# A change to a kernel

A Trainium2 kernel in raw Bass. Each change is traced through the code before it is run; then its result is given, and at the end why.

## The inputs

From the reference program:

~~~python
kernel_name = 'mk_seq_preln_d1_jaxref_r8_e99c20'
~~~

The reference program's inputs, by name, type and shape:

~~~text
L0_attn_hidden_size: float32 [2, 1024, 512]
L0_attn_Wq_c: float32 [192, 512]
L0_attn_bq_c: float32 [192]
L0_attn_Wq_up: float32 [6144, 192]
L0_attn_bq_up: float32 [6144]
L0_attn_Wkv_c: float32 [128, 512]
L0_attn_bkv_c: float32 [128]
L0_attn_Wkv_up: float32 [8192, 64]
L0_attn_bkv_up: float32 [8192]
L0_attn_Wo: float32 [512, 128]
L0_attn_bo: float32 [512]
L0_ffn_k0: bool [512, 512]
L0_ffn_s0: float32 []
L0_ffn_k1: bool [512, 512]
L0_ffn_s1: float32 []
L0_ffn_k2: bool [512, 512]
L0_ffn_s2: float32 []
~~~

## The kernel

This version passes the check below. Parts that the changes do not touch are left out, as marked.

~~~python
from contextlib import ExitStack
from functools import partial
import numpy as np
import concourse.bass as bass
from concourse import mybir
F32 = mybir.dt.float32
F32R = mybir.dt.float32r
F16 = mybir.dt.float16
U8 = mybir.dt.uint8
I32 = mybir.dt.int32
ACT = mybir.ActivationFunctionType
ALU = mybir.AluOpType
AX = mybir.AxisListType
ds = bass.ds
P = 128
NH = 32
NOPE, ROPE, VH = 128, 64, 128
QHEAD = NOPE + ROPE
QL, KVL = 192, 64
QB = QL - P
HID = 512
KT = HID // P
BATCH, SEQ = 2, 1024
TOK = BATCH * SEQ
TT = TOK // P
BLK = 512
NB = TOK // BLK
UN = BLK // P
KEYT = SEQ // P
NG = NB * NH
EPS = 1e-5
SCALE = float(1.0 / np.sqrt(QHEAD))
EXC = round(HID * 0.8)
INH = float(np.float32(-0.8 / (1.0 - 0.8)))
R_WK = QL
R_BK = R_WK + KVL
R_BQ = R_BK + 1
R_QR = R_BQ + 1
R_N = R_QR + 2 * ROPE
HG = 4
LIFT = float(12 * np.log(2.0))
NORM_MAX = 23.0
TINY = 1e-30
def f32(ap):
    return ap.bitcast(F32)
def prepare(nc, dram, keep):
    with ExitStack() as ctx:
        sb = lambda n, s, d=F32: ctx.enter_context(nc.sbuf_tensor(n, s, d))
        ps = lambda n: ctx.enter_context(nc.psum_tensor(n, [P, 512], F32))
        sem = lambda n: ctx.enter_context(nc.semaphore(n))
        raw = [sb(f"raw{i}", [P, HG, R_N]) for i in range(2)]
        full = sb("w_full", [P, HG, 2, P])
        split = [sb(f"w_split{i}", [P, HG, 3, P], F32R) for i in range(2)]
        wcA, wcB, bqk, bqr = (sb(n, [P, NH]) for n in ("wcA", "wcB", "bqk", "bqr"))
        wcAH, wcAL, wcBHL = (sb(n, [P, NH], F32R) for n in ("wcAH", "wcAL", "wcBHL"))
        scales = sb("scales", [P, HG, 2, ROPE])
        x_all = sb("x_all", [P, TT, HID])
        xn, xnH, xnL = keep["x0"], sb("xnH", [P, KT, BLK], F32R), sb("xnL", [P, KT, BLK], F32R)
# ... lines 59 to 65 left out
        junk = [sb(f"squares{i}", [P, HG, P]) for i in range(2)]
# ... lines 67 to 76 left out
        raw_in = [sem(f"raw_in{i}") for i in range(2)]
        split_out = [sem(f"split_out{i}") for i in range(2)]
        x_half = sem("x_half")
        bias_in, w_in, x_in, absorbed, emptied, rope_done, half_done, split_done, const = (
            sem(n) for n in ("bias_in", "w_in", "x_in", "absorbed", "emptied", "rope_done", "half_done", "split_done", "const"))
        stats, std_done, rstd_done, xn_ready, xn_used, xnH_ready, xnL_ready, wlH_ready, wlL_ready = (
            sem(n) for n in ("stats_p", "std_done", "rstd_done", "xn_ready", "xn_used", "xnH_ready", "xnL_ready",
                             "wlH_ready", "wlL_ready"))
# ... lines 85 to 88 left out
        qbound_done, q_step, reach_done, term_turned, top_spread, squared, wsum_clear, roots_out, c_ready = (
            sem(n) for n in ("qbound_done", "q_step", "reach_done", "term_turned", "top_spread", "squared", "wsum_clear",
                             "roots_out", "c_ready"))
# ... lines 92 to 94 left out
        W = 66
        B0 = UN * KVL
        REACH, TERM, TOP = 3, 6, 7
# ... lines 98 to 101 left out
        def turns(eng, head, turn):
            head(0)
            with eng.Fori(0, NB - 1) as n:
                turn(n, n + 1)
            turn(NB - 1, None)
        @block.gpsimd
        def _(pool):
            for free in (emptied, proj_out, latent_low, n_out, split_done, xn_used, xnL_ready, xnL_ready, *split_out):
                pool.sem_inc(free, 1)
            nc.gpsimd.memset(ident[:], 0.0).then_inc(const, 1)
            nc.gpsimd.memset(ones[:], 1.0).then_inc(const, 1)
            nc.gpsimd.memset(eps[:], EPS).then_inc(const, 1)
            nc.gpsimd.memset(scales[:], SCALE).then_inc(const, 1)
            nc.gpsimd.memset(ones_all[:], 1.0).then_inc(const, 1)
            pool.sem_inc(squared, 1)
            pool.wait_ge(const, 5)
            nc.gpsimd.affine_select(out=ident[:], in_=ident[:], compare_op=ALU.not_equal, fill=1.0, base=0,
                                    pattern=[[-1, P]], channel_multiplier=1).then_inc(const, 1)
            pool.wait_ge(wlH_ready, 1)
            pool.wait_ge(xn_ready, UN)
            for j in range(3):
                c = slice(j * P, (j + 1) * P)
                nc.gpsimd.tensor_tensor(wlL[:, :, c], wl[:, :, c], f32(wlH[:, :, c]), ALU.subtract).then_inc(wlL_ready, 1)
            def scale_rope(n, i):
                pool.wait_ge(raw_in[i], 16 * n + 16)
                pool.wait_ge(split_done, 2 * n + i + 1)
                nc.gpsimd.tensor_tensor(full[:, :, :, KVL:P], raw[i][:, :, R_QR:R_N].rearrange("p h (s c) -> p h s c", s=2),
                                        scales[:], ALU.mult).then_inc(rope_done, 1)
            def low_latents(n, which):
                tok = ds(n * BLK, BLK)
                for j in which:
                    src, rows, part = ((kvf, P, "kvT"), (qaf, P, "qa"), (qbf, P, "qb"))[j]
                    pool.wait_ge(proj_out, 3 * n + j + 2)
                    high = keep[part + "H"][0:rows, tok]
                    nc.gpsimd.tensor_tensor(keep[part + "L"][0:rows, tok], src[0:rows, :], high if j == 0 else f32(high),
                                            ALU.subtract).then_inc(latent_low, 1)
            nc.gpsimd.memset(wsum[:], 0.0).then_inc(wsum_clear, 1)
            nc.gpsimd.memset(f32(split[1][:, :, 0, :]), 0.0).then_inc(wsum_clear, 1)
            nc.gpsimd.memset(f32(split[1][0:QB, :, 2, :]), 0.0).then_inc(wsum_clear, 1)
            with pool.Fori(0, NB - 1) as n:
                scale_rope(n, 0)
                low_latents(n, range(3))
                scale_rope(n, 1)
            scale_rope(NB - 1, 0)
            low_latents(NB - 1, (0,))
            scale_rope(NB - 1, 1)
            low_latents(NB - 1, (1, 2))
        @block.sync
        def _(sp):
            def load(g, i):
                sp.dma_start(raw[i][:], dram["raw"][g].rearrange("p (h c) -> p h c", h=HG)).then_inc(raw_in[i], 16)
            def load_x(n):
                sp.wait_ge(x_in, 16 * n)
                sp.dma_start(x_all[:, UN * n:UN * (n + 1), :],
                             dram["x"][n * BLK:(n + 1) * BLK, :].rearrange("(t p) d -> p t d", p=P)).then_inc(x_in, 16)
            def store(g, i):
                sp.dma_start(dram["weff"][g].rearrange("h p c -> p h c"),
                             f32(split[i][:].rearrange("p h t c -> p h (t c)"))).then_inc(split_out[i], 16)
            for half, loaded in enumerate((x_half, x_in)):
                sp.dma_start(x_all[:, 2 * half:2 * half + 2, :],
                             dram["x"][2 * half * P:2 * (half + 1) * P, :].rearrange("(t p) d -> p t d", p=P)).then_inc(loaded, 16)
            sp.dma_start(wl[:], dram["wlT"].rearrange("(k p) c -> p k c", p=P)).then_inc(w_in, 16)
            sp.dma_start(pb[:], dram["pb"]).then_inc(w_in, 16)
            load_x(1)
            load(0, 0)
            load(1, 1)
            sp.dma_start(bqr[P - ROPE:P, :], dram["bqrT"]).then_inc(bias_in, 16)
            load_x(2)
            load_x(3)
            with sp.Fori(0, groups // 2 - 1) as g2:
                for i in range(2):
                    sp.wait_ge(half_done, 4 * g2 + 2 * i + 1)
                    load(2 * g2 + i + 2, i)
                    sp.wait_ge(split_done, 2 * g2 + i + 2)
                    store(2 * g2 + i, i)
            for i in range(2):
                sp.wait_ge(split_done, groups + i)
                store(groups - 2 + i, i)
            for i in range(2):
                sp.wait_ge(split_out[i], 16 * (groups // 2) + 1)
            for i in range(2):
                sp.dma_start(f32(keep["weff"][i][:].rearrange("p t c -> p (t c)")),
                             dram["weff_h"][i]).then_inc(keep["weff_in"][i], 16)
        @block.tensor
        def _(pe):
# ... lines 187 to 225 left out
            def turn(n, nxt):
                if nxt is None:
                    project(n, (0,))
                    pe.wait_ge(wabs_ready, 3)
                    for c in (1, 2):
                        for k in range(KT):
                            last = mm(psT[0][:, c - 1:c], wabs[:, k, c * P:(c + 1) * P], ones[:], start=(k == 0),
                                      stop=(k == KT - 1))
                    last.then_inc(qbound_done, 1)
                    absorb(n, 0)
                    project(n, (1,))
                    absorb(n, 1)
                    project(n, (2,))
                else:
                    project(n, range(3))
                    turned(nxt, (0, 1))
                    absorb(n, 0)
                pe.wait_ge(n_out, n + 1)
                pe.wait_ge(proj_out, 3 * n + 2)
                if nxt is not None:
                    turned(nxt, (2, 3))
                turn_back(n)
                if nxt is not None:
                    absorb(n, 1)
# ... lines 250 to 278 left out
        def _(act):
# ... lines 280 to 298 left out
            def head(n):
# ... lines 300 to 306 left out
                read_turned(n, range(UN))
                nc.scalar.activation(wabs[:, :, P:3 * P], wl[:, :, P:3 * P], ACT.Square).then_inc(wabs_ready, 1)
                act.wait_ge(wsum_clear, 3)
            def squares(g, i):
                act.wait_ge(split_done, g + 2)
                act.wait_ge(squared, 2 * g + 3)
                nc.scalar.activation(junk[0][:], f32(split[i][:, :, 0, :]), ACT.Square,
                                     accum_out=wsum[:, 0, ds(g + 1, 1)]).then_inc(squared, 1)
                nc.scalar.activation(junk[1][0:QB], f32(split[i][0:QB, :, 2, :]), ACT.Square,
                                     accum_out=wsum[0:QB, 1, ds(g + 1, 1)]).then_inc(squared, 1)
            def read_projected(n, which):
                tok = ds(n * BLK, BLK)
                for j in which:
                    out, src, hi = ((kvf, psA, "kvTH"), (qaf, psB, "qaH"), (qbf, psC, "qbH"))[j]
                    act.wait_ge(proj_done, 3 * n + j + 1)
                    if j == 0:
                        act.wait_ge(k_scaled, 1)
                    factor, bias = (scale[:, 0:1], kbias[:, 0:1]) if j == 0 else (1.0, pb[:, j:j + 1])
                    nc.scalar.activation(out[:], src[:], ACT.Identity, bias=bias, scale=factor)
                    nc.scalar.activation(keep[hi][:, tok], src[:], ACT.Identity, bias=bias, scale=factor).then_inc(proj_out, 1)
            def turn(n, nxt):
                if nxt is not None:
                    deviation(nxt)
                act.wait_ge(n_out, n + 1)
                act.wait_ge(latent_low, 3 * n + 1)
                if nxt is not None:
                    read_projected(n, range(3))
                    read_turned(nxt, (0, 1))
                    read_absorbed(n, 0)
                    squares(2 * n - 1, 1)
                    read_turned(nxt, (2, 3))
                    read_absorbed(n, 1)
                    squares(2 * n, 0)
                else:
                    read_projected(n, (0,))
                    read_absorbed(n, 0)
                    squares(2 * n - 1, 1)
                    read_projected(n, (1,))
                    read_absorbed(n, 1)
                    squares(2 * n, 0)
                    read_projected(n, (2,))
                    squares(2 * n + 1, 1)
# ... lines 349 to 359 left out
        def _(dve):
# ... lines 361 to 386 left out
            def split_absorbed(n, i):
# ... lines 388 to 390 left out
                v.scalar_tensor_tensor(out=bqk[:, heads], in0=raw[i][:, :, R_BK], scalar=SCALE,
                                       in1=raw[i][:, :, R_BQ], op0=ALU.mult, op1=ALU.mult)
                dve.wait_ge(rope_done, g + 1)
                dve.wait_ge(emptied, g + 2)
                dve.wait_ge(split_out[i], 16 * n + 1)
                dve.wait_ge(squared, 2 * g + 1)
                high, low = split[i][:, :, 0, :], split[i][:, :, 1, :]
                v.tensor_copy(high, full[:, :, 0, :]).then_inc(half_done, 1)
                v.tensor_copy(split[i][0:QB, :, 2, :], full[0:QB, :, 1, :]).then_inc(half_done, 1)
                dve.wait_ge(half_done, 2 * g + 1)
                v.tensor_tensor(low, full[:, :, 0, :], f32(high), ALU.subtract)
                dve.wait_ge(half_done, 2 * g + 2)
                v.tensor_tensor(split[i][QB:P, :, 2, :], full[0:QB, :, 1, :], f32(split[i][0:QB, :, 2, :]),
                                ALU.subtract).then_inc(split_done, 1)
            def scales_of_latents():
                dve.wait_ge(bound_done, 1)
                dve.wait_ge(wabs_ready, 2)
# ... lines 408 to 462 left out
            def turn(n, nxt):
                if nxt is not None:
                    norm(nxt)
                if nxt is not None:
                    low_turned(nxt, (0, 1))
                split_absorbed(n, 0)
                if nxt is not None:
                    low_turned(nxt, (2, 3))
                split_absorbed(n, 1)
                if nxt is None:
                    dve.wait_ge(qbound_done, 1)
                    v.tensor_copy(rooted[:, 0:2], psT[0][:, 0:2]).then_inc(q_step, 1)
                    dve.wait_ge(emptied, groups + 1)
                    v.tensor_copy(wcAH[:], wcA[:]).then_inc(wc_high, 1)
                    v.tensor_copy(wcBHL[0:QB, :], wcB[0:QB, :]).then_inc(wc_high, 1)
                    dve.wait_ge(wc_high, 2)
                    v.tensor_tensor(wcAL[:], wcA[:], f32(wcAH[:]), ALU.subtract)
                    v.tensor_tensor(wcBHL[QB:P, :], wcB[0:QB, :], f32(wcBHL[0:QB, :]), ALU.subtract).then_inc(wc_ready, 1)
                dve.wait_ge(n_done, n + 1)
                four = psN[:, 0:UN * KVL].rearrange("p (u c) -> p u c", u=UN)
                kvn = keep["kvn"][:, ds(UN * n, UN), :]
                v.tensor_copy(kvn[:, :, 0:KVL], four).then_inc(n_high, 1)
                dve.wait_ge(n_high, n + 1)
                v.tensor_tensor(kvn[:, :, KVL:P], four, kvn[:, :, 0:KVL], ALU.subtract).then_inc(n_out, 1)
# ... lines 487 to 490 left out
            v.tensor_copy(keep["c_all"][:].rearrange("p (n h u) -> p n u h", n=NB, h=NH),
                          psA[:].rearrange("p (n u h) -> p n u h", n=NB, h=NH)).then_inc(c_ready, 1)
            dve.wait_ge(c_ready, 1)
            v.scalar_tensor_tensor(out=keep["c_lift"][:], in0=keep["c_all"][:], scalar=LIFT, in1=keep["c_all"][:],
                                   op0=ALU.add, op1=ALU.subtract)
SLOTS = 3
def attention(nc, dram, keep):
    with ExitStack() as ctx:
        sb = lambda n, s, d=F32: ctx.enter_context(nc.sbuf_tensor(n, s, d))
        sem = lambda n: ctx.enter_context(nc.semaphore(n))
        weff, weff_in = keep["weff"], keep["weff_in"]
        wv = [sb(f"wv{i}", [P, VH]) for i in range(2)]
        wvH, wvL = keep["wvH"], keep["wvL"]
        qef = [sb(f"qef{i}", [P, BLK]) for i in range(2)]
        qeH = [sb(f"qeH{i}", [P, BLK], F16) for i in range(3)]
        qeL = [sb(f"qeL{i}", [P, BLK], F16) for i in range(3)]
        halves = [sb(f"halves{i}", [P, 2, SEQ], F16) for i in range(UN)]
        PT = [sb(f"PT{i}", [P, 2 * KEYT, BLK], F16) for i in range(2)]
        prob0 = sb("prob0", [P, SEQ])
        wvs = sb("wv_scaled", [KVL, VH])
        onorm, onormH, onormL = (keep[n] for n in ("onorm", "onormH", "onormL"))
        row = [sb(f"recip_row{i}", [P, BLK]) for i in range(2)]
        mx, shift, rs, recip = (sb(n, [P, 2 * UN]) for n in ("mx", "shift", "rs", "recip"))
        row1, one2, sized = sb("row1", [P, KT, 2]), sb("one2", [P, 2]), sb("sized", [P, 2])
        bv, ones = sb("bv", [NH, VH]), sb("ones_row", [NH, BLK])
        unit = sb("unit_tile", [P, VH])
        S = ctx.enter_context(nc.psum_tensor("S", [P, SLOTS, SEQ], F32))
        O = ctx.enter_context(nc.psum_tensor("O", [P, BLK], F32))
        V = ctx.enter_context(nc.psum_tensor("V", [P, BLK], F32))
        wv_in = [sem(f"wv_in{i}") for i in range(2)]
        turned = [sem(f"turned{i}") for i in range(UN)]
        weff_next = [sem(f"weff_next{i}") for i in range(2)]
        names = ("bv_in", "ones_set", "scores_ready", "max_ready", "shift_ready", "probs_ready",
                 "high_out", "low_out", "low0_out", "recip_ready", "row_filled", "pv_done", "onorm_ready", "wv_done", "vsum_out",
                 "wv_split", "onorm_high", "onorm_low", "ffn_in", "row_ready", "bo_added", "projected0", "summed0",
                 "stats0", "std0_done", "rstd0_done", "sign_ready", "q_filled", "q_high", "q_copied", "q_low", "row_out")
        (bv_in, ones_set, scores_ready, max_ready, shift_ready, probs_ready, high_out, low_out, low0_out,
         recip_ready, row_filled, pv_done, onorm_ready, wv_done, vsum_out,
         wv_split, onorm_high, onorm_low, ffn_in, row_ready, bo_added, projected0, summed0,
         stats0, std0_done, rstd0_done, sign_ready, q_filled, q_high, q_copied, q_low, row_out) = (sem(n) for n in names)
        ident = keep["ident"]
        projection = [V[:]] * (UN - 1) + [S[:, 0, 0:BLK]]
        block = ctx.enter_context(nc.Block())
        def steps(eng, body, after=2):
            for g in range(NG):
                body(g, g // NH, g % NH, g % 2)
            for g in range(NG, NG + after):
                body(g, NB, g - NG, g % 2)
        def exists(g):
            return 0 <= g < NG
        def lows(t):
            return (UN - 1) * (t // UN) + t % UN
        def turns(g, par):
            return g // 2 + 1
        @block.sync
        def _(sp):
            sp.dma_start(bv[:], dram["bv"]).then_inc(bv_in, 16)
            sp.dma_start(keep["x0"][:], dram["x"][0:BLK, :].rearrange("(t p) d -> p t d", p=P)).then_inc(ffn_in, 16)
            sp.dma_start(keep["wo"][:], dram["woT"]).then_inc(ffn_in, 16)
            sp.dma_start(keep["bo"][:], dram["bo"].partition_broadcast(P)).then_inc(ffn_in, 16)
            for j in range(3):
                sp.dma_start(keep["flags"][:, j], dram[f"k{j}"].rearrange("(k p) n -> p k n", p=P)).then_inc(ffn_in, 16)
                sp.dma_start(keep["sc"][:, j:j + 1], dram[f"s{j}"].partition_broadcast(P)).then_inc(ffn_in, 16)
            def turn(g, u, par):
                if u:
                    sp.wait_ge(low_out, lows(UN * g + u))
                else:
                    sp.wait_ge(low0_out, g + 1)
                sp.dma_start(PT[par][:, :, u * P:(u + 1) * P], halves[u][:].rearrange("p t s -> p (t s)"),
                             transpose=True).then_inc(turned[u], 16)
            def body(g, b, h, par):
                if exists(g):
                    if g >= 2:
                        sp.wait_ge(pv_done, g - 1)
                    for u in range(UN):
                        turn(g, u, par)
            steps(sp, body, after=0)
        @block.gpsimd
        def _(pool):
            copied = sem("wv_copied")
            nc.gpsimd.memset(ones[:], 1.0).then_inc(ones_set, 1)
            nc.gpsimd.memset(unit[:], 1.0).then_inc(ones_set, 1)
            pool.wait_ge(ones_set, 2)
            nc.gpsimd.tensor_scalar(unit[:], unit[:], keep["inv"][:], None, ALU.mult).then_inc(ones_set, 1)
            pool.wait_ge(ones_set, 3)
            row, row2 = keep["row"], keep["row2"]
# ... lines 577 to 598 left out
            def biased(t):
                nc.gpsimd.tensor_tensor(keep["x0"][:, t, :], keep["x0"][:, t, :], keep["bo"][:], ALU.add).then_inc(bo_added, 1)
            ahead = {20 + t: partial(biased, t) for t in range(UN)} | {28: rows, 36: signed_rows}
            ahead |= {40 + 2 * (KT * j + k): partial(weights, j, k) for j in range(3) for k in range(KT)}
            def split_q(k):
                pool.wait_ge(q_copied, k + 1)
                nc.gpsimd.tensor_copy(qeH[k % 3][:], qef[k % 2][:]).then_inc(q_high, 1)
                pool.wait_ge(q_high, k + 1)
                nc.gpsimd.tensor_tensor(qeL[k % 3][:], qef[k % 2][:], qeH[k % 3][:], ALU.subtract).then_inc(q_low, 1)
            def load_weights(k):
                pool.wait_ge(q_filled, k - 1)
                pool.dma_start(f32(weff[k % 2][:].rearrange("p t c -> p (t c)")),
                               dram["weff_h"][k % NH]).then_inc(weff_next[k % 2], 16)
            load_weights(2)
            split_q(0)
            split_q(1)
            def body(g, b, h, par):
                if exists(g - 2) and exists(g - 1):
                    pool.wait_ge(onorm_ready, g - 1)
                    if g >= 3:
                        pool.wait_ge(wv_done, g - 2)
                    nc.gpsimd.tensor_copy(onormH[:], onorm[:]).then_inc(onorm_high, 1)
                    pool.wait_ge(onorm_high, g - 1)
                    nc.gpsimd.tensor_tensor(onormL[:], onorm[0:KVL, :], f32(onormH[0:KVL, :]), ALU.subtract).then_inc(onorm_low, 1)
                if exists(g):
                    pool.wait_ge(high_out, UN * g + 1)
                    nc.gpsimd.tensor_tensor(halves[0][:, 1, :], prob0[:], halves[0][:, 0, :], ALU.subtract).then_inc(low0_out, 1)
                    if g >= 2:
                        pool.wait_ge(wv_split, g - 1)
                    pool.dma_start(wv[par][:], dram["wv"][h]).then_inc(wv_in[par], 16)
                if exists(g + 3):
                    load_weights(g + 3)
                if exists(g - 1):
                    i = 1 - par
                    if g >= 3:
                        pool.wait_ge(wv_done, g - 2)
                    pool.wait_ge(wv_in[i], 16 * turns(g - 1, i))
                    nc.gpsimd.tensor_tensor(wvH[i][:], wv[i][:], unit[:], ALU.mult).then_inc(copied, 1)
                    nc.gpsimd.tensor_tensor(wvs[:], wv[i][0:KVL, :], unit[0:KVL, :], ALU.mult).then_inc(copied, 1)
                    pool.wait_ge(copied, 2 * g)
                    nc.gpsimd.tensor_tensor(wvL[i][:], wvs[:], f32(wvH[i][0:KVL, :]), ALU.subtract).then_inc(wv_split, 1)
                if exists(g + 2):
                    split_q(g + 2)
                if g in ahead:
                    pool.wait_ge(ffn_in, 16 * 9)
                    ahead[g]()
            steps(pool, body)
        @block.tensor
        def _(pe):
            mm = nc.tensor.matmul
            def project_queries(nxt):
                b, i = nxt // NH, nxt % 2
                if nxt < 2:
                    pe.wait_ge(weff_in[i], 16)
                else:
                    pe.wait_ge(weff_next[i], 16 * (nxt // 2))
                tok = slice(b * BLK, (b + 1) * BLK)
                w = weff[i]
                mm(O[:], w[:, 0, :], keep["qaH"][:, tok], start=True, stop=False)
                mm(O[:], w[:, 0, :], keep["qaL"][:, tok], start=False, stop=False)
                mm(O[:], w[:, 1, :], keep["qaH"][:, tok], start=False, stop=False)
                mm(O[:], w[:, 2, :], keep["qbH"][:, tok], start=False, stop=False)
                mm(O[:], w[:, 2, :], keep["qbL"][:, tok], start=False, stop=True).then_inc(q_filled, 1)
            project_queries(0)
            for _ in range(8):
# ... lines 664 to 755 left out
        def _(act):
            def copy_q(nxt):
                h, i = nxt % NH, nxt % 2
                act.wait_ge(q_filled, nxt + 1)
                if nxt >= 2:
                    act.wait_ge(q_low, nxt - 1)
                bias, factor = keep["beff"][:, h:h + 1], keep["qscale"][:, 0:1]
                nc.scalar.activation(qef[i][:], O[:], ACT.Identity, bias=bias, scale=factor).then_inc(q_copied, 1)
            nc.scalar.activation(rs[:, 0:1], keep["unscale"][:], ACT.Exp)
            copy_q(0)
            copy_q(1)
            def body(g, b, h, par):
                def probabilities(u):
                    return prob0[:] if u == 0 else S[:, (UN * g + u) % SLOTS, :]
                def exp(u):
                    t, col = UN * g + u, par * UN + u
                    act.wait_ge(shift_ready, t + 1)
                    if g and u == 0:
                        act.wait_ge(low0_out, g)
                    nc.scalar.activation(probabilities(u), S[:, t % SLOTS, :], ACT.Exp, bias=shift[:, col:col + 1],
                                         scale=keep["unscale"][:, 0:1],
                                         accum_out=rs[:, col:col + 1]).then_inc(probs_ready, 1)
                def high(u):
                    t = UN * g + u
                    act.wait_ge(probs_ready, t + 1)
                    if g:
                        act.wait_ge(turned[u], 16 * g)
                    nc.scalar.activation(halves[u][:, 0, :], probabilities(u), ACT.Copy).then_inc(high_out, 1)
                def copy_row(out):
                    act.wait_ge(row_filled, g)
                    if g >= 3:
                        act.wait_ge(onorm_ready, g - 2)
                    nc.scalar.activation(row[1 - par][:], out, ACT.Copy).then_inc(row_out, 1)
                if exists(g):
                    for u in range(UN):
                        if u == 3 and exists(g + 2):
                            copy_q(g + 2)
                        exp(u)
                        if u == 3 and exists(g - 1):
                            copy_row(O[:])
                        high(u)
                if g == NG:
                    copy_row(S[:, 2, 0:BLK])
                    act.wait_ge(row_ready, 1)
                    act.wait_ge(stats0, 2 * UN)
                    nc.scalar.activation(keep["std0"][:], keep["mv0"][:, :, 1], ACT.Sqrt,
                                         bias=keep["eps4"][:]).then_inc(std0_done, 1)
            steps(act, body)
        @block.vector
        def _(dve):
# ... lines 806 to 810 left out
            def body(g, b, h, par):
# ... lines 812 to 825 left out
                    v.tensor_tensor(keep["x0"][:, t, :], projection[t], keep["x0"][:, t, :], ALU.add).then_inc(summed0, 1)
# ... lines 827 to 884 left out
                if g == NG:
                    dve.wait_ge(std0_done, 1)
                    v.reciprocal(keep["rstd0"][:], keep["std0"][:]).then_inc(rstd0_done, 1)
                    dve.wait_ge(rstd0_done, 1)
                    for t in range(UN):
                        v.tensor_scalar(keep["xn2"][:, t, :], keep["x0"][:, t, :], keep["mv0"][:, t, 0:1],
                                        keep["rstd0"][:, t:t + 1], ALU.subtract, ALU.mult)
                if g == NG + 1:
                    normalized()
                    dve.wait_ge(wv_done, NG - 1)
                    v.tensor_copy(keep["vsum"][:, (NB - 1) * BLK:NB * BLK], V[:]).then_inc(vsum_out, 1)
            steps(dve, body)
def feed_forward(nc, dram, keep):
    with ExitStack() as ctx:
        sb = lambda n, s, d=F32: ctx.enter_context(nc.sbuf_tensor(n, s, d))
        ps = lambda n: ctx.enter_context(nc.psum_tensor(n, [P, 512], F32))
        sem = lambda n: ctx.enter_context(nc.semaphore(n))
        x0, wo, bo, eps, factor, vsum, xn2 = (keep[n] for n in ("x0", "wo", "bo", "eps4", "factor", "vsum", "xn2"))
        onorm, onormH, onormL = (keep[n] for n in ("onorm", "onormH", "onormL"))
        wvH, wvL = (keep[n][1] for n in ("wvH", "wvL"))
# ... lines 905 to 910 left out
        L = [ps(f"L{i}") for i in range(4)]
        C = [ps(f"C{i}") for i in range(4)]
        x_in = [sem(f"x1_in{n}") for n in range(NB)]
# ... lines 914 to 924 left out
        def _(sp):
            for n in range(1, NB):
                sp.dma_start(x1[:, UN * (n - 1):UN * n, :],
                             dram["x"][n * BLK:(n + 1) * BLK, :].rearrange("(t p) d -> p t d", p=P)).then_inc(x_in[n], 16)
            for n in range(NB - 1):
                sp.wait_ge(y_done, UN * n + UN)
                sp.dma_start(dram["out"][n * BLK:(n + 1) * BLK, :].rearrange("(t p) d -> p t d", p=P),
                             y[n % 2][:]).then_inc(stored[n % 2], 16)
            for t in range(UN):
                sp.wait_ge(y_done, UN * (NB - 1) + t + 1)
                sp.dma_start(dram["out"][(UN * (NB - 1) + t) * P:(UN * (NB - 1) + t + 1) * P, :],
                             y[(NB - 1) % 2][:, t, :]).then_inc(stored[1], 16)
            sp.wait_ge(stored[0], 16 * 2)
            sp.wait_ge(stored[1], 16 * (1 + UN))
        @block.gpsimd
        def _(pool):
            nc.gpsimd.tensor_copy(onormH[:], onorm[:]).then_inc(last_high, 1)
            pool.wait_ge(last_high, 1)
            nc.gpsimd.tensor_tensor(onormL[:], onorm[0:KVL, :], f32(onormH[0:KVL, :]), ALU.subtract).then_inc(last_low, 1)
            for n in range(1, NB):
                pool.wait_ge(x_in[n], 16)
                if n > 1:
                    pool.wait_ge(normed, UN * (n - 1))
                for t in range(UN):
                    nc.gpsimd.tensor_tensor(tokens(n, t), tokens(n, t), bo[:], ALU.add).then_inc(x_bo, 1)
# ... lines 950 to 966 left out
            def turn(n):
                if n:
                    pe.wait_ge(summed, UN * n)
                    pe.wait_ge(normed, UN * n)
                for k in range(KT):
                    for t in range(UN):
                        last = nc.tensor.transpose(C[k][:, t * P:(t + 1) * P], xn2[:, t, k * P:(k + 1) * P], ident[:])
                    last.then_inc(turned, 1)
# ... lines 975 to 1006 left out
        def _(act):
            def deviation(n):
                act.wait_ge(stats, 2 * UN * n)
                nc.scalar.activation(std[:], mv[:, :, 1], ACT.Sqrt, bias=eps[:]).then_inc(std_done, 1)
            def high(n):
                for k in range(KT):
                    act.wait_ge(turned, KT * n + k + 1)
                    if n:
                        act.wait_ge(layers_done, 3 * KT * (n - 1) + KT)
                    nc.scalar.activation(aH[0][:, k, :], C[k][:], ACT.Copy).then_inc(high_in, 1)
            def relu(n, layer):
                for m in range(KT):
                    act.wait_ge(layers_done, 3 * KT * n + layer * KT + m + 1)
                    nc.scalar.activation(aH[layer + 1][:, m, :], L[m][:], ACT.Relu).then_inc(relu_done, 1)
            high(0)
            for n in range(NB):
                relu(n, 0)
                if n + 1 < NB:
                    deviation(n + 1)
                relu(n, 1)
                if n + 1 < NB:
                    high(n + 1)
        @block.vector
        def _(dve):
            v = nc.vector
            def norm(n):
                for t in range(UN):
                    dve.wait_ge(x_bo, UN * (n - 1) + t + 1)
                    dve.wait_ge(projected, UN * (n - 1) + t + 1)
                    v.tensor_tensor(tokens(n, t), C[t][:], tokens(n, t), ALU.add).then_inc(summed, 1)
                for t in range(UN):
                    dve.wait_ge(summed, UN * (n - 1) + t + 1)
                    v.bn_stats(st[:, t, :], tokens(n, t)).then_inc(stats, 1)
                for t in range(UN):
                    dve.wait_ge(stats, 2 * UN * (n - 1) + t + 1)
                    v.bn_aggr(mv[:, t, :], st[:, t, :]).then_inc(stats, 1)
                dve.wait_ge(std_done, n)
                v.reciprocal(rstd[:], std[:]).then_inc(rstd_done, 1)
                dve.wait_ge(rstd_done, n)
                for t in range(UN):
                    v.tensor_scalar(xn2[:, t, :], tokens(n, t), mv[:, t, 0:1], rstd[:, t:t + 1],
                                    ALU.subtract, ALU.mult).then_inc(normed, 1)
            def low(n):
                for k in range(KT):
                    dve.wait_ge(high_in, KT * n + k + 1)
                    v.tensor_tensor(aL[0][:, k, :], C[k][:], aH[0][:, k, :], ALU.subtract).then_inc(split_in, 1)
            def split(n, layer):
                for m in range(KT):
                    dve.wait_ge(relu_done, 2 * KT * n + layer * KT + m + 1)
                    v.scalar_tensor_tensor(out=aL[layer + 1][:, m, :], in0=L[m][:], scalar=0.0, in1=aH[layer + 1][:, m, :],
                                           op0=ALU.max, op1=ALU.subtract).then_inc(split_h, 1)
            low(0)
            for n in range(NB):
                split(n, 0)
                if n == 0:
                    last = vsum[:, (NB - 1) * BLK:NB * BLK]
                    dve.wait_ge(last_out, 1)
                    v.tensor_tensor(last, C[UN - 1][:], last, ALU.add).then_inc(last_added, 1)
                if n + 1 < NB:
                    norm(n + 1)
                split(n, 1)
                if n + 1 < NB:
                    low(n + 1)
                if n > 1:
                    dve.wait_ge(stored[n % 2], 16)
                for t in range(UN):
                    dve.wait_ge(layers_done, 3 * KT * n + 2 * KT + t + 1)
                    v.scalar_tensor_tensor(out=y[n % 2][:, t, :], in0=L[t][:], scalar=factor[:, 0:1], in1=tokens(n, t),
                                           op0=ALU.mult, op1=ALU.add).then_inc(y_done, 1)
def layer(nc, dram):
    with ExitStack() as ctx:
        sb = lambda n, s, d=F32: ctx.enter_context(nc.sbuf_tensor(n, s, d))
        keep = {
            "ident": sb("ident", [P, P]), "vsum": sb("vsum", [P, TOK]), "x0": sb("x0", [P, UN, HID]),
            "wo": sb("wo", [P, HID]), "bo": sb("bo", [P, HID]), "flags": sb("flags", [P, 3, KT, HID], U8),
            "sc": sb("sc", [P, 3]), "row": sb("row", [P, KT]), "row2": sb("row2", [P, KT, 2]), "eps4": sb("eps4", [P, 1]),
            "st0": sb("st0", [P, UN, 6]), "mv0": sb("mv0", [P, UN, 2]), "std0": sb("std0", [P, UN]), "rstd0": sb("rstd0", [P, UN]),
            "weff": [sb(f"weff{i}", [P, 3, P], F32R) for i in range(2)],
            "weff_in": [ctx.enter_context(nc.semaphore(f"weff_in{i}")) for i in range(2)],
            "beff": sb("beff", [P, NH]), "c_all": sb("c_all", [P, NG * UN]), "c_lift": sb("c_lift", [P, NG * UN]),
            "inv": sb("kv_inv", [P, 1]), "qscale": sb("q_scale", [P, 1]), "unscale": sb("unscale", [P, 1]),
# ... lines 1088 to 1097 left out
            "wvH": [sb(f"wvH{i}", [P, VH], F32R) for i in range(2)],
# ... lines 1099 to 1127 left out
def kernel(**inputs):
# ... lines 1129 to 1132 left out
    dram = {n: nc.dram_tensor("in_" + n, v.shape, mybir.dt.from_np(v.dtype), kind="ExternalInput").ap()
            for n, v in arrays.items()}
    dram["out"] = nc.dram_tensor("out", (TOK, HID), F32, kind="ExternalOutput").ap()
    dram["weff"] = nc.dram_tensor("weff_scratch", (NH // HG, HG, P, 3 * P), F32, kind="Internal").ap()
    dram["weff_h"] = dram["weff"].rearrange("g h p c -> (g h) p c")
    layer(nc, dram)
    r = run_bass_kernel_spmd(nc, [{"in_" + n: v for n, v in arrays.items()}], core_ids=[0])
    return r.results[0]["out"].reshape(BATCH, SEQ, HID)
~~~

## The check

Each version is built for the chip and then run in the instruction-level simulator with its race detector on. The run must end, and the outputs must be finite and agree with the reference within bounds. A version can fail by a data race, a semaphore race, a deadlock, NaN or inf, wrong values, a read of memory that it has not written, or a refusal by the build. The simulator fills memory that was never written with NaN and refuses most reads of bytes that still belong to an earlier tile.

## Change 1, to the kernel above

~~~diff
--- before.py
+++ after.py
@@ -50,7 +50,7 @@
         sem = lambda n: ctx.enter_context(nc.semaphore(n))
         raw = [sb(f"raw{i}", [P, HG, R_N]) for i in range(2)]
         full = sb("w_full", [P, HG, 2, P])
-        split = [sb(f"w_split{i}", [P, HG, 3, P], F32R) for i in range(2)]
+        split = [sb(f"w_split{i}", [P, HG, 2, P]) for i in range(2)]
         wcA, wcB, bqk, bqr = (sb(n, [P, NH]) for n in ("wcA", "wcB", "bqk", "bqr"))
         wcAH, wcAL, wcBHL = (sb(n, [P, NH], F32R) for n in ("wcAH", "wcAL", "wcBHL"))
         scales = sb("scales", [P, HG, 2, ROPE])
@@ -77,8 +77,8 @@
         raw_in = [sem(f"raw_in{i}") for i in range(2)]
         split_out = [sem(f"split_out{i}") for i in range(2)]
         x_half = sem("x_half")
-        bias_in, w_in, x_in, absorbed, emptied, rope_done, half_done, split_done, const = (
-            sem(n) for n in ("bias_in", "w_in", "x_in", "absorbed", "emptied", "rope_done", "half_done", "split_done", "const"))
+        bias_in, w_in, x_in, absorbed, emptied, rope_done, split_done, const = (
+            sem(n) for n in ("bias_in", "w_in", "x_in", "absorbed", "emptied", "rope_done", "split_done", "const"))
         stats, std_done, rstd_done, xn_ready, xn_used, xnH_ready, xnL_ready, wlH_ready, wlL_ready = (
             sem(n) for n in ("stats_p", "std_done", "rstd_done", "xn_ready", "xn_used", "xnH_ready", "xnL_ready",
                              "wlH_ready", "wlL_ready"))
@@ -136,8 +136,8 @@
                     nc.gpsimd.tensor_tensor(keep[part + "L"][0:rows, tok], src[0:rows, :], high if j == 0 else f32(high),
                                             ALU.subtract).then_inc(latent_low, 1)
             nc.gpsimd.memset(wsum[:], 0.0).then_inc(wsum_clear, 1)
-            nc.gpsimd.memset(f32(split[1][:, :, 0, :]), 0.0).then_inc(wsum_clear, 1)
-            nc.gpsimd.memset(f32(split[1][0:QB, :, 2, :]), 0.0).then_inc(wsum_clear, 1)
+            nc.gpsimd.memset(split[1][:, :, 0, :], 0.0).then_inc(wsum_clear, 1)
+            nc.gpsimd.memset(split[1][0:QB, :, 1, :], 0.0).then_inc(wsum_clear, 1)
             with pool.Fori(0, NB - 1) as n:
                 scale_rope(n, 0)
                 low_latents(n, range(3))
@@ -156,7 +156,7 @@
                              dram["x"][n * BLK:(n + 1) * BLK, :].rearrange("(t p) d -> p t d", p=P)).then_inc(x_in, 16)
             def store(g, i):
                 sp.dma_start(dram["weff"][g].rearrange("h p c -> p h c"),
-                             f32(split[i][:].rearrange("p h t c -> p h (t c)"))).then_inc(split_out[i], 16)
+                             split[i][:].rearrange("p h t c -> p h (t c)")).then_inc(split_out[i], 16)
             for half, loaded in enumerate((x_half, x_in)):
                 sp.dma_start(x_all[:, 2 * half:2 * half + 2, :],
                              dram["x"][2 * half * P:2 * (half + 1) * P, :].rearrange("(t p) d -> p t d", p=P)).then_inc(loaded, 16)
@@ -170,9 +170,8 @@
             load_x(3)
             with sp.Fori(0, groups // 2 - 1) as g2:
                 for i in range(2):
-                    sp.wait_ge(half_done, 4 * g2 + 2 * i + 1)
+                    sp.wait_ge(split_done, 2 * g2 + i + 2)
                     load(2 * g2 + i + 2, i)
-                    sp.wait_ge(split_done, 2 * g2 + i + 2)
                     store(2 * g2 + i, i)
             for i in range(2):
                 sp.wait_ge(split_done, groups + i)
@@ -180,7 +179,7 @@
             for i in range(2):
                 sp.wait_ge(split_out[i], 16 * (groups // 2) + 1)
             for i in range(2):
-                sp.dma_start(f32(keep["weff"][i][:].rearrange("p t c -> p (t c)")),
+                sp.dma_start(keep["whole"][i][:].rearrange("p t c -> p (t c)"),
                              dram["weff_h"][i]).then_inc(keep["weff_in"][i], 16)
         @block.tensor
         def _(pe):
@@ -310,9 +309,9 @@
             def squares(g, i):
                 act.wait_ge(split_done, g + 2)
                 act.wait_ge(squared, 2 * g + 3)
-                nc.scalar.activation(junk[0][:], f32(split[i][:, :, 0, :]), ACT.Square,
+                nc.scalar.activation(junk[0][:], split[i][:, :, 0, :], ACT.Square,
                                      accum_out=wsum[:, 0, ds(g + 1, 1)]).then_inc(squared, 1)
-                nc.scalar.activation(junk[1][0:QB], f32(split[i][0:QB, :, 2, :]), ACT.Square,
+                nc.scalar.activation(junk[1][0:QB], split[i][0:QB, :, 1, :], ACT.Square,
                                      accum_out=wsum[0:QB, 1, ds(g + 1, 1)]).then_inc(squared, 1)
             def read_projected(n, which):
                 tok = ds(n * BLK, BLK)
@@ -394,14 +393,9 @@
                 dve.wait_ge(emptied, g + 2)
                 dve.wait_ge(split_out[i], 16 * n + 1)
                 dve.wait_ge(squared, 2 * g + 1)
-                high, low = split[i][:, :, 0, :], split[i][:, :, 1, :]
-                v.tensor_copy(high, full[:, :, 0, :]).then_inc(half_done, 1)
-                v.tensor_copy(split[i][0:QB, :, 2, :], full[0:QB, :, 1, :]).then_inc(half_done, 1)
-                dve.wait_ge(half_done, 2 * g + 1)
-                v.tensor_tensor(low, full[:, :, 0, :], f32(high), ALU.subtract)
-                dve.wait_ge(half_done, 2 * g + 2)
-                v.tensor_tensor(split[i][QB:P, :, 2, :], full[0:QB, :, 1, :], f32(split[i][0:QB, :, 2, :]),
-                                ALU.subtract).then_inc(split_done, 1)
+                v.tensor_copy(split[i][:, :, 0, :], full[:, :, 0, :])
+                v.tensor_copy(split[i][0:QB, :, 1, :], full[0:QB, :, 1, :])
+                v.tensor_copy(split[i][QB:P, :, 1, :], full[0:QB, :, 1, :]).then_inc(split_done, 1)
             def scales_of_latents():
                 dve.wait_ge(bound_done, 1)
                 dve.wait_ge(wabs_ready, 2)
@@ -494,19 +488,21 @@
             v.scalar_tensor_tensor(out=keep["c_lift"][:], in0=keep["c_all"][:], scalar=LIFT, in1=keep["c_all"][:],
                                    op0=ALU.add, op1=ALU.subtract)
 SLOTS = 3
+WP = 4
 def attention(nc, dram, keep):
     with ExitStack() as ctx:
         sb = lambda n, s, d=F32: ctx.enter_context(nc.sbuf_tensor(n, s, d))
         sem = lambda n: ctx.enter_context(nc.semaphore(n))
-        weff, weff_in = keep["weff"], keep["weff_in"]
-        wv = [sb(f"wv{i}", [P, VH]) for i in range(2)]
+        whole, weff_in = keep["whole"], keep["weff_in"]
+        weff = [sb(f"weff{i}", [P, 3, P], F32R) for i in range(2)]
+        wv = sb("wv", [P, NH, VH])
         wvH, wvL = keep["wvH"], keep["wvL"]
         qef = [sb(f"qef{i}", [P, BLK]) for i in range(2)]
         qeH = [sb(f"qeH{i}", [P, BLK], F16) for i in range(3)]
         qeL = [sb(f"qeL{i}", [P, BLK], F16) for i in range(3)]
         halves = [sb(f"halves{i}", [P, 2, SEQ], F16) for i in range(UN)]
         PT = [sb(f"PT{i}", [P, 2 * KEYT, BLK], F16) for i in range(2)]
-        prob0 = sb("prob0", [P, SEQ])
+        prob0 = keep["xn2"][:, 0:2, :].rearrange("p t d -> p (t d)")
         wvs = sb("wv_scaled", [KVL, VH])
         onorm, onormH, onormL = (keep[n] for n in ("onorm", "onormH", "onormL"))
         row = [sb(f"recip_row{i}", [P, BLK]) for i in range(2)]
@@ -517,16 +513,16 @@
         S = ctx.enter_context(nc.psum_tensor("S", [P, SLOTS, SEQ], F32))
         O = ctx.enter_context(nc.psum_tensor("O", [P, BLK], F32))
         V = ctx.enter_context(nc.psum_tensor("V", [P, BLK], F32))
-        wv_in = [sem(f"wv_in{i}") for i in range(2)]
+        wv_in = [sem(f"wv_in{i}") for i in range(WP)]
         turned = [sem(f"turned{i}") for i in range(UN)]
         weff_next = [sem(f"weff_next{i}") for i in range(2)]
         names = ("bv_in", "ones_set", "scores_ready", "max_ready", "shift_ready", "probs_ready",
                  "high_out", "low_out", "low0_out", "recip_ready", "row_filled", "pv_done", "onorm_ready", "wv_done", "vsum_out",
-                 "wv_split", "onorm_high", "onorm_low", "ffn_in", "row_ready", "bo_added", "projected0", "summed0",
+                 "wv_split", "weff_high", "weff_split", "onorm_high", "onorm_low", "ffn_in", "row_ready", "bo_added", "projected0", "summed0",
                  "stats0", "std0_done", "rstd0_done", "sign_ready", "q_filled", "q_high", "q_copied", "q_low", "row_out")
         (bv_in, ones_set, scores_ready, max_ready, shift_ready, probs_ready, high_out, low_out, low0_out,
          recip_ready, row_filled, pv_done, onorm_ready, wv_done, vsum_out,
-         wv_split, onorm_high, onorm_low, ffn_in, row_ready, bo_added, projected0, summed0,
+         wv_split, weff_high, weff_split, onorm_high, onorm_low, ffn_in, row_ready, bo_added, projected0, summed0,
          stats0, std0_done, rstd0_done, sign_ready, q_filled, q_high, q_copied, q_low, row_out) = (sem(n) for n in names)
         ident = keep["ident"]
         projection = [V[:]] * (UN - 1) + [S[:, 0, 0:BLK]]
@@ -540,17 +536,16 @@
             return 0 <= g < NG
         def lows(t):
             return (UN - 1) * (t // UN) + t % UN
-        def turns(g, par):
-            return g // 2 + 1
         @block.sync
         def _(sp):
-            sp.dma_start(bv[:], dram["bv"]).then_inc(bv_in, 16)
-            sp.dma_start(keep["x0"][:], dram["x"][0:BLK, :].rearrange("(t p) d -> p t d", p=P)).then_inc(ffn_in, 16)
-            sp.dma_start(keep["wo"][:], dram["woT"]).then_inc(ffn_in, 16)
-            sp.dma_start(keep["bo"][:], dram["bo"].partition_broadcast(P)).then_inc(ffn_in, 16)
-            for j in range(3):
+            def load_values(piece):
+                heads = slice(piece * NH // WP, (piece + 1) * NH // WP)
+                sp.dma_start(wv[:, heads, :], dram["wv"][heads].rearrange("h p c -> p h c")).then_inc(wv_in[piece], 16)
+            def load_layer(j):
                 sp.dma_start(keep["flags"][:, j], dram[f"k{j}"].rearrange("(k p) n -> p k n", p=P)).then_inc(ffn_in, 16)
                 sp.dma_start(keep["sc"][:, j:j + 1], dram[f"s{j}"].partition_broadcast(P)).then_inc(ffn_in, 16)
+            sp.dma_start(bv[:], dram["bv"]).then_inc(bv_in, 16)
+            load_values(0)
             def turn(g, u, par):
                 if u:
                     sp.wait_ge(low_out, lows(UN * g + u))
@@ -564,6 +559,16 @@
                         sp.wait_ge(pv_done, g - 1)
                     for u in range(UN):
                         turn(g, u, par)
+                    if g in (1, 3, 5):
+                        load_values((g + 1) // 2)
+                    if g == 7:
+                        sp.dma_start(keep["x0"][:], dram["x"][0:BLK, :].rearrange("(t p) d -> p t d", p=P)).then_inc(ffn_in, 16)
+                    if g == 9:
+                        sp.dma_start(keep["wo"][:], dram["woT"]).then_inc(ffn_in, 16)
+                    if g == 11:
+                        sp.dma_start(keep["bo"][:], dram["bo"].partition_broadcast(P)).then_inc(ffn_in, 16)
+                    if g in (13, 14, 15):
+                        load_layer(g - 13)
             steps(sp, body, after=0)
         @block.gpsimd
         def _(pool):
@@ -606,12 +611,31 @@
                 pool.wait_ge(q_high, k + 1)
                 nc.gpsimd.tensor_tensor(qeL[k % 3][:], qef[k % 2][:], qeH[k % 3][:], ALU.subtract).then_inc(q_low, 1)
             def load_weights(k):
-                pool.wait_ge(q_filled, k - 1)
-                pool.dma_start(f32(weff[k % 2][:].rearrange("p t c -> p (t c)")),
+                pool.dma_start(whole[k % 2][:].rearrange("p t c -> p (t c)"),
                                dram["weff_h"][k % NH]).then_inc(weff_next[k % 2], 16)
+            def split_weights(k):
+                i = k % 2
+                if k < 2:
+                    pool.wait_ge(weff_in[i], 16)
+                else:
+                    pool.wait_ge(weff_next[i], 16 * (k // 2))
+                    pool.wait_ge(q_filled, k - 1)
+                nc.gpsimd.tensor_copy(weff[i][:, 0, :], whole[i][:, 0, :]).then_inc(weff_high, 1)
+                nc.gpsimd.tensor_copy(weff[i][:, 2, :], whole[i][:, 1, :]).then_inc(weff_high, 1)
+                pool.wait_ge(weff_high, 3 * k + 2)
+                nc.gpsimd.tensor_tensor(weff[i][:, 1, :], whole[i][:, 0, :], f32(weff[i][:, 0, :]), ALU.subtract).then_inc(weff_high, 1)
+                pool.wait_ge(weff_high, 3 * k + 3)
+                nc.gpsimd.tensor_tensor(weff[i][QB:P, 2, :], whole[i][QB:P, 1, :], f32(weff[i][QB:P, 2, :]),
+                                        ALU.subtract).then_inc(weff_split, 1)
+                pool.wait_ge(weff_split, k + 1)
+            split_weights(0)
             load_weights(2)
+            split_weights(1)
+            load_weights(3)
             split_q(0)
             split_q(1)
+            split_weights(2)
+            load_weights(4)
             def body(g, b, h, par):
                 if exists(g - 2) and exists(g - 1):
                     pool.wait_ge(onorm_ready, g - 1)
@@ -622,19 +646,19 @@
                     nc.gpsimd.tensor_tensor(onormL[:], onorm[0:KVL, :], f32(onormH[0:KVL, :]), ALU.subtract).then_inc(onorm_low, 1)
                 if exists(g):
                     pool.wait_ge(high_out, UN * g + 1)
-                    nc.gpsimd.tensor_tensor(halves[0][:, 1, :], prob0[:], halves[0][:, 0, :], ALU.subtract).then_inc(low0_out, 1)
-                    if g >= 2:
-                        pool.wait_ge(wv_split, g - 1)
-                    pool.dma_start(wv[par][:], dram["wv"][h]).then_inc(wv_in[par], 16)
+                    nc.gpsimd.tensor_tensor(halves[0][:, 1, :], prob0, halves[0][:, 0, :], ALU.subtract).then_inc(low0_out, 1)
                 if exists(g + 3):
-                    load_weights(g + 3)
+                    split_weights(g + 3)
+                if exists(g + 5):
+                    load_weights(g + 5)
                 if exists(g - 1):
                     i = 1 - par
                     if g >= 3:
                         pool.wait_ge(wv_done, g - 2)
-                    pool.wait_ge(wv_in[i], 16 * turns(g - 1, i))
-                    nc.gpsimd.tensor_tensor(wvH[i][:], wv[i][:], unit[:], ALU.mult).then_inc(copied, 1)
-                    nc.gpsimd.tensor_tensor(wvs[:], wv[i][0:KVL, :], unit[0:KVL, :], ALU.mult).then_inc(copied, 1)
+                    of = (g - 1) % NH
+                    pool.wait_ge(wv_in[of * WP // NH], 16)
+                    nc.gpsimd.tensor_tensor(wvH[i][:], wv[:, of, :], unit[:], ALU.mult).then_inc(copied, 1)
+                    nc.gpsimd.tensor_tensor(wvs[:], wv[0:KVL, of, :], unit[0:KVL, :], ALU.mult).then_inc(copied, 1)
                     pool.wait_ge(copied, 2 * g)
                     nc.gpsimd.tensor_tensor(wvL[i][:], wvs[:], f32(wvH[i][0:KVL, :]), ALU.subtract).then_inc(wv_split, 1)
                 if exists(g + 2):
@@ -648,10 +672,7 @@
             mm = nc.tensor.matmul
             def project_queries(nxt):
                 b, i = nxt // NH, nxt % 2
-                if nxt < 2:
-                    pe.wait_ge(weff_in[i], 16)
-                else:
-                    pe.wait_ge(weff_next[i], 16 * (nxt // 2))
+                pe.wait_ge(weff_split, nxt + 1)
                 tok = slice(b * BLK, (b + 1) * BLK)
                 w = weff[i]
                 mm(O[:], w[:, 0, :], keep["qaH"][:, tok], start=True, stop=False)
@@ -766,7 +787,7 @@
             copy_q(1)
             def body(g, b, h, par):
                 def probabilities(u):
-                    return prob0[:] if u == 0 else S[:, (UN * g + u) % SLOTS, :]
+                    return prob0 if u == 0 else S[:, (UN * g + u) % SLOTS, :]
                 def exp(u):
                     t, col = UN * g + u, par * UN + u
                     act.wait_ge(shift_ready, t + 1)
@@ -886,6 +907,7 @@
                     dve.wait_ge(std0_done, 1)
                     v.reciprocal(keep["rstd0"][:], keep["std0"][:]).then_inc(rstd0_done, 1)
                     dve.wait_ge(rstd0_done, 1)
+                    dve.wait_ge(low0_out, NG)
                     for t in range(UN):
                         v.tensor_scalar(keep["xn2"][:, t, :], keep["x0"][:, t, :], keep["mv0"][:, t, 0:1],
                                         keep["rstd0"][:, t:t + 1], ALU.subtract, ALU.mult)
@@ -1081,7 +1103,7 @@
             "wo": sb("wo", [P, HID]), "bo": sb("bo", [P, HID]), "flags": sb("flags", [P, 3, KT, HID], U8),
             "sc": sb("sc", [P, 3]), "row": sb("row", [P, KT]), "row2": sb("row2", [P, KT, 2]), "eps4": sb("eps4", [P, 1]),
             "st0": sb("st0", [P, UN, 6]), "mv0": sb("mv0", [P, UN, 2]), "std0": sb("std0", [P, UN]), "rstd0": sb("rstd0", [P, UN]),
-            "weff": [sb(f"weff{i}", [P, 3, P], F32R) for i in range(2)],
+            "whole": [sb(f"weff_whole{i}", [P, 2, P]) for i in range(2)],
             "weff_in": [ctx.enter_context(nc.semaphore(f"weff_in{i}")) for i in range(2)],
             "beff": sb("beff", [P, NH]), "c_all": sb("c_all", [P, NG * UN]), "c_lift": sb("c_lift", [P, NG * UN]),
             "inv": sb("kv_inv", [P, 1]), "qscale": sb("q_scale", [P, 1]), "unscale": sb("unscale", [P, 1]),
@@ -1133,7 +1155,7 @@
     dram = {n: nc.dram_tensor("in_" + n, v.shape, mybir.dt.from_np(v.dtype), kind="ExternalInput").ap()
             for n, v in arrays.items()}
     dram["out"] = nc.dram_tensor("out", (TOK, HID), F32, kind="ExternalOutput").ap()
-    dram["weff"] = nc.dram_tensor("weff_scratch", (NH // HG, HG, P, 3 * P), F32, kind="Internal").ap()
+    dram["weff"] = nc.dram_tensor("weff_scratch", (NH // HG, HG, P, 2 * P), F32, kind="Internal").ap()
     dram["weff_h"] = dram["weff"].rearrange("g h p c -> (g h) p c")
     layer(nc, dram)
     r = run_bass_kernel_spmd(nc, [{"in_" + n: v for n, v in arrays.items()}], core_ids=[0])
~~~

### Trace

1. The hunks in order.
 - Prepare: `split` becomes `[P, HG, 2, P]` F32.
 - `half_done` is removed.
 - The zero memsets of `split[1]` use plane 1 instead of plane 2.
 - `store` drops the cast.
 - SP `load` waits on `split_done`.
 - The last two DMAs fill `keep["whole"]`.
 - `squares` reads planes 0 and 1.
 - `split_absorbed` becomes three copies.
 - Attention: `weff` is local; `wv` holds all heads; `prob0` is a view of `xn2`; `wv_in` has 4 entries; `weff_high` and `weff_split` are new; `turns` goes.
 - SP loads `wv` in pieces and the `ffn_in` inputs at g=7 to 15.
 - Pool gains `split_weights`; `load_weights` loses its `q_filled` wait; the per-head `wv` DMA and its `wv_split` wait go.
 - PE waits on `weff_split`; DVE gains `low0_out >= NG`; `keep` and the DRAM scratch change shape.

2. `split_absorbed`. For g=2n+i, the DVE waits `rope_done >= g+1`, `emptied >= g+2`, `split_out[i] >= 16n+1`, `squared >= 2g+1`, then copies `full[:, :, 0]`, `full[0:QB, :, 1]` twice. Only the third copy increments `split_done`. Is one increment enough for the two earlier copies? The Trainium skill states the VectorE queue is strict FIFO, and a held or drained instruction follows its predecessor's pipe flush, so the last write's completion covers the earlier ones. The three read only `full` and write disjoint parts, so no read-after-write lies between them. The third copy goes from partitions 0-63 to 64-127 with one input, so the two-input quadrant rule does not apply. The removed `half_done` waits served only the subtractions, which are gone.

3. SP `load`. Old wait: `half_done >= 4*g2+2i+1`, that is 2g+1. New: `split_done >= g+2`. Pool seeds `split_done` with 1, so g+2 means split g is complete. At g=0 that is 2, at g=5 (last in the loop, g2=2) it is 7. The raw readers are the `bqk` operation earlier on the DVE, Pool's `scale_rope` (covered by `rope_done`) and absorption on PE (covered by `emptied`, whose increment is in left-out `read_absorbed`). Does the later load close a cycle? Split g needs raw g and store g-2; store g-2 is issued before SP waits for split g. No cycle.

4. Stores and shapes. `split[i]` viewed as `p h (t c)` is [128, 4, 256]; `dram["weff"][g]` as `p h c` is [128, 4, 256]. `weff_h[i]` is [128, 256], and `whole[i]` flattens to 256. SP first waits `split_out[i] >= 16*4+1 = 65`: seed 1 plus four stores with groups 8. The DRAM reads follow the writes.

5. `squares(-1, 1)` reads `split[1][:, :, 0]` and `split[1][0:QB, :, 1]`. Both are zeroed by the changed memsets, and ACT waits `wsum_clear >= 3` in `head`. The lower half of plane 1 is not read before split 1 writes it. Later squares read unrounded values, which only moves a norm bound slightly. The next overwrite of `split[i]` still waits on `squared`.

6. `split_weights`, counts. Each k adds three to `weff_high`: two copies and the plane-1 subtraction. k=0: waits 2, then 3; `weff_split` 1. k=2: waits 8 and 9; k=127: 383 and 384, `weff_split` 128. The subtraction into `weff[i][QB:P, 2, :]` is in place and elementwise, after the copy it reads has been waited for. The operands are SBUF only and start at the same partition, as GpSimd needs. Value: `whole` plane 1 carries the same 64 rows in both halves, so rows 64-127 become B minus rounded B, as before. Plane 1 is A minus rounded A. The results go directly into F32R, so the five matmuls see the same planes.

7. `whole` and `weff` reuse. `load_weights(k+2)` is issued after `split_weights(k)` ends with `pool.wait_ge(weff_split, k+1)`, so all reads of `whole[k%2]` are over. Sequence: split 0, load 2, split 1, load 3, split 2, load 4; body 0: split 3, load 5; body 122: split 125, load 127; body 124: split 127. Waits on `weff_next[i]` are `16*(k//2)`: k=2 and 3 give 16, k=127 gives 1008 with loads 3,5,...,127 numbering 63. One DMA per semaphore is in flight. The write of `weff[k%2]` waits `q_filled >= k-1`, which is the completion of `project_queries(k-2)`, its last reader printed.

8. Deadlock at start and in steady state. `split_weights(0)` waits only on `weff_in`. `split_q(0)` and `split_q(1)` need projections 0 and 1, whose weights are already split. `split_weights(2)` needs `q_filled >= 1`. In body g Pool does split g+3, which needs projection g+1; that projection's weights came in body g-2. The old code put `load_weights(g+3)` with the same `q_filled >= g+2` at the same place, and PE waited for that load, so no dependency moved later than its old Pool position. `body` on PE is left out.

9. The removed `wv_split` wait. `wvs` is rewritten each body and read by `wvL`. Does the removal leave body g's write unordered with body g-1's read on Pool? From g=2 on, body g issues `onormH` and waits `onorm_high >= g-1` before the `wvs` write, and for g up to 124 also waits on `weff_split`. These instructions follow body g-1's `wvL` on Pool. Each core serves its own partitions in order, and `wvs` uses the same partitions in both. At g=128 the `onorm_high >= 127` wait still stands. Closed. `wvH[i]` and `wvL[i]` reuse keeps `wv_done >= g-2`.

10. `wv` loads. Piece p covers heads 8p to 8p+7; `of * WP // NH` gives 0 for 0..7, 1 for 8, 3 for 31. Piece 1 is issued at SP g=1 and needed in Pool body 9; piece 3 at g=5, needed in body 25. SP at g=5 waits `pv_done >= 4` only. Each semaphore is incremented once, waited at 16, and `wv` is never overwritten, so the next batches reread it safely.

11. `ffn_in`. Three single loads at 7, 9, 11 and two in each of 13, 14, 15 make nine, matching `16 * 9`. The first printed wait is Pool body 20; SP at 15 needs `pv_done >= 14`, met long before. Plain DMAs beside the transposes need no ordering by the Trainium skill's DMA page. Other readers sit in left-out lines.

12. `prob0` over `xn2[:, 0:2, :]`: 2 × 512 = 1024 = SEQ. Writer: ACT exp(0), waiting `low0_out >= g`. Readers: ACT `high(0)` and Pool's low subtraction, which waits `high_out`. The next user is the DVE's `xn2` write at g=NG; would it overwrite head 127's probabilities? `dve.wait_ge(low0_out, NG)` requires the 128th subtraction, itself after `high(0)`. Feed-forward reads after that write.

13. Space. Attention now, per partition: wv 16384, weff 3072, qef 4096, qeH 3072, qeL 3072, halves 16384, PT 32768, wvs 512, row 4096, bv 512, ones 2048, unit 512: 86528 plus small tiles. Prepare before the change, printed part: raw 12352, full 4096, split 12288, scales 2048, x_all 32768, xnH and xnL 16384, junk 4096, seven small 896: 84928, plus `wl`, `wlH`, `wlL` at 4×384 words each, 18432, giving 103360. Each phase has its own ExitStack over `keep`, which shrinks by 1024. Attention likely stays below what already fitted.

14. Weighing. No fault was found. The riskiest access is `prob0` sharing `xn2`, closed by `dve.wait_ge(low0_out, NG)`; next is `whole` reuse, closed by the trailing `weff_split` wait. Left-out uses of `half_done` or the old `weff` remain the only open risk. The forecast is a pass.

Verdict before the run: it passes the check (chance of passing: 83 in 100).

### Result

The version passed the check. It also gave the right result on a Trainium2 chip.

## Why change 1 passed

A near version failed with a data race:

~~~text
RaceCondition: Serialization hazard (Pool instruction with Q7 core 4 reading SBUF partitions 64-79 then Pool instruction with Q7 core 0 reading SBUF partitions 64-79): the earlier instruction is Pool instruction #43 and engine Pool is only synchronized with Pool instructions through #42 when the current instruction issues; two Q7 cores both reading, or both writing, the same 16 SBUF partitions at the same time can corrupt data and hang the Pool engine (seen on trn2 hardware). Make the Pool engine wait for the earlier instruction's completion before it issues the current one.
Earlier instruction:
[cut]
~~~

From that version to this one:

~~~diff
--- before.py
+++ after.py
@@ -612,5 +612,4 @@
                 nc.gpsimd.tensor_tensor(qeL[k % 3][:], qef[k % 2][:], qeH[k % 3][:], ALU.subtract).then_inc(q_low, 1)
             def load_weights(k):
-                pool.wait_ge(weff_split, k - 1)
                 pool.dma_start(whole[k % 2][:].rearrange("p t c -> p (t c)"),
                                dram["weff_h"][k % NH]).then_inc(weff_next[k % 2], 16)
@@ -624,9 +623,10 @@
                 nc.gpsimd.tensor_copy(weff[i][:, 0, :], whole[i][:, 0, :]).then_inc(weff_high, 1)
                 nc.gpsimd.tensor_copy(weff[i][:, 2, :], whole[i][:, 1, :]).then_inc(weff_high, 1)
-                pool.wait_ge(weff_high, 2 * k + 1)
-                nc.gpsimd.tensor_tensor(weff[i][:, 1, :], whole[i][:, 0, :], f32(weff[i][:, 0, :]), ALU.subtract)
-                pool.wait_ge(weff_high, 2 * k + 2)
+                pool.wait_ge(weff_high, 3 * k + 2)
+                nc.gpsimd.tensor_tensor(weff[i][:, 1, :], whole[i][:, 0, :], f32(weff[i][:, 0, :]), ALU.subtract).then_inc(weff_high, 1)
+                pool.wait_ge(weff_high, 3 * k + 3)
                 nc.gpsimd.tensor_tensor(weff[i][QB:P, 2, :], whole[i][QB:P, 1, :], f32(weff[i][QB:P, 2, :]),
                                         ALU.subtract).then_inc(weff_split, 1)
+                pool.wait_ge(weff_split, k + 1)
             split_weights(0)
             load_weights(2)
~~~

The place most likely to break is the last subtraction in `split_weights`, on `weff[i][QB:P, 2, :]`. It starts at partition 64, so its Q7 core 0 handles partitions 64-79. The instruction before it, on `weff[i][:, 1, :]`, spans all partitions, so its core 4 reads the same 64-79. The message supplies the deciding rule: two cores both reading, or both writing, the same 16 partitions need a completion wait between the instructions.

In the near version the plane-1 subtraction had no increment. The next wait, `pool.wait_ge(weff_high, 2 * k + 2)`, covered only the two copies. The message is cut. "Through #42" with #43 uncovered fits these lines: #42 is likely the second copy, #43 the plane-1 subtraction, and the refused instruction the QB one.

Here the subtraction increments `weff_high`, and `pool.wait_ge(weff_high, 3 * k + 3)` waits for all three instructions. For k=0 that is 3, for k=127 it is 384.

The trailing `pool.wait_ge(weff_split, k + 1)` guards the opposite side: the next Pool instruction that starts at partition 0 is issued after the QB one completes. It also replaces `pool.wait_ge(weff_split, k - 1)` before the reload of `whole`.

The trace in hindsight. Step 6 decided it, through the counts `weff_high` 3k+2 and 3k+3, which recount correctly. It took them only as read-after-write waits and did not see that the shifted start puts different cores on the same partitions. Step 7 credits the trailing wait with `whole` reuse alone. Step 10 is false where it says SP "at g=5 waits `pv_done >= 4` only": `load_values(3)` also follows the four `turn` calls, with `low0_out >= 6` and the `low_out` waits; the conclusion stands. Step 8's "no dependency moved later than its old Pool position" holds for the loop bodies only: `split_weights(2)` now follows `split_q(1)`, while the old `load_weights(2)` came before `split_q(0)`, and weights 0 and 1 did not depend on Pool in attention before; the run still ends. Step 3 rests partly on left-out `read_absorbed`, step 5 on the unseen use of the norm bound, step 8 on the left-out PE body. The pass settles the doubt in step 14 about left-out uses of `half_done` and the old `weff`.

To carry over. When a change adds a Pool compute instruction that starts at a nonzero partition, check that completion waits separate it, before and after, from Pool instructions with a different start that touch the same partitions, reads included.
